# A change to a kernel

A Trainium2 kernel in raw Bass. Each change is traced through the code before it is run; then its result is given, and at the end why.

## The inputs

From the reference program:

~~~python
kernel_name = 'mk_vit_tower_d1_tok_img256_7a7a50'
~~~

The reference program's inputs, by name, type and shape:

~~~text
x: float32 [32, 3, 336, 336]
L0_tok_W: float32 [256, 768]
L0_tok_b: float32 [256]
L0_attn_Wqkv: float32 [256, 1536]
L0_attn_Wout: float32 [512, 256]
L0_attn_bout: float32 [256]
L0_ffn_W_fx: float32 [256, 512]
L0_ffn_b_fx: float32 [512]
L0_ffn_W_x: float32 [256, 512]
L0_ffn_b_x: float32 [512]
L0_ffn_W_slice: float32 [64, 64]
L0_ffn_b_slice: float32 [64]
L0_ffn_W_q: float32 [64, 64]
L0_ffn_W_k: float32 [64, 64]
L0_ffn_W_v: float32 [64, 64]
L0_ffn_W_out: float32 [512, 256]
L0_ffn_b_out: float32 [256]
L0_ffn_temperature: float32 [1, 8, 1, 1]
~~~

## The kernel

This version passes the check below. Parts that the changes do not touch are left out, as marked.

~~~python
import concourse.bass as bass
from concourse import mybir
from contextlib import ExitStack
BATCH, CHANNELS, SIDE, PATCH = 32, 3, 336, 16
GRID = SIDE // PATCH
TOKENS = GRID * GRID
E = 256
PATCH_K = CHANNELS * PATCH * PATCH
HEADS, DH, KNN = 8, 64, 32
SLICES = 64
INNER = HEADS * DH
P = 128
ROWS = 112
NT = 4
NP = ROWS * NT
LAST = TOKENS - (NT - 1) * ROWS
KT = PATCH_K // P
EC = E // P
PAIRS = HEADS // 2
# ... lines 20 to 29 left out
WIDE = NT * P
# ... lines 31 to 44 left out
class Image:
    def __init__(self, reg, off):
        self.reg, self.off = reg, off
    def count(self, per, k):
        c = self.off * per + k
        return c if self.reg is None else self.reg * (2 * per) + c
    def index(self):
        return self.off if self.reg is None else self.reg * 2 + self.off
    def back(self, n):
        return Image(self.reg, self.off - n)
    def exists(self):
        return self.reg is not None or 0 <= self.off < BATCH
    def turn(self):
        return self.off % 2
class Turn(Image):
    SHIFT = {"Z": -2, "A": -1, "B": 0, "F": 1, "G": 2}
    def role(self, name):
        img = Image(self.reg, self.off + self.SHIFT[name])
        return img if img.exists() else None
    def roles(self):
        return [self.role(x) for x in "ZABFG"]
    def before(self):
        return Turn(self.reg, self.off - 1)
class Ring:
    def __init__(self, banks, sems, slots, fills=None):
        self.banks, self.slots, self.sems, self.fills = banks, slots, sems, fills or {}
        self.at = {(kind, k): n for n, (role, kind, k) in enumerate(slots)}
        self.per = {kind: sum(1 for s in slots if s[1] == kind) for _, kind, _ in slots}
    def bank(self, kind, k, turn):
        return self.banks[(self.at[kind, k] + turn.off * len(self.slots)) % len(self.banks)]
    def bank_of(self, kind, k, img):
        return self.bank(kind, k, Turn(img.reg, img.off - Turn.SHIFT[self.slots[self.at[kind, k]][0]]))
    def full_of(self, kind):
        return self.sems[kind][0]
    def free_of(self, kind):
        return self.sems[kind][1]
    def emptied(self, kind, k, turn):
        n, back = self.at[kind, k] - len(self.banks), turn
        for _ in range(3 * len(self.slots)):
            while n < 0:
                n, back = n + len(self.slots), back.before()
            role, other, j = self.slots[n]
            img = back.role(role)
            if img is not None:
                return [self.gone(other, img, j)]
            n -= len(self.banks)
        return []
    def holds(self, kind, img, k):
        f = self.fills.get(kind, 1)
        return self.sems[kind][0], img.count(self.per[kind] * f, (k + 1) * f)
    def gone(self, kind, img, k):
        return self.sems[kind][1], img.count(self.per[kind], k + 1)
def build(nc, xt, wtok, btok, wqkv, wout, bout, wfx, bfx, wxT, bx, wslice, bslice, temp,
# ... lines 98 to 101 left out
    with ctx:
# ... lines 103 to 125 left out
        wqkv_h, wqkv_l = sb("wqkv_h", [P, EC, 3 * INNER], fp16), sb("wqkv_l", [P, EC, 3 * INNER], fp16)
        wout_h, wout_l = sb("wout_h", [P, PAIRS, E], fp16), sb("wout_l", [P, PAIRS, E], fp16)
        wfx_h, wfx_l = sb("wfx_h", [P, EC, INNER], fp16), sb("wfx_l", [P, EC, INNER], fp16)
        wlog_h, wlog_l = sb("wlog_h", [P, EC, INNER], fp16), sb("wlog_l", [P, EC, INNER], fp16)
# ... lines 130 to 132 left out
        wvo_s = sb("wvo_s", [P, PAIRS, E])
        patches = [sb(f"patches{b}", [P, KT, P]) for b in range(2)]
        hX = sb("hX", [P, NT, E])
        hY = [sb(f"hY{b}", [P, NT, E]) for b in range(2)]
        bn1 = sb("bn1", [P, NT, 6])
        mv1 = sb("mv1", [P, NT, 2])
        ve1 = sb("ve1", [P, NT])
        rstd1 = sb("rstd1", [P, NT])
        x2row = sb("x2row", [P, NT])
        z = sb("z", [P, NT, E])
        zT_h = [sb(f"zT_h{b}", [P, EC, WIDE], fp16) for b in range(2)]
        zT_l = [sb(f"zT_l{b}", [P, EC, WIDE], fp16) for b in range(2)]
        x2diag = sb("x2diag", [P, NT, P])
        x2 = sb("x2", [P, NP])
# ... lines 147 to 157 left out
        h2 = sb("h2", [P, NT, E])
        bn2 = sb("bn2", [P, NT, 6])
        mv2 = sb("mv2", [P, NT, 2])
        ve2 = sb("ve2", [P, NT])
        rstd2 = sb("rstd2", [P, NT])
        z2 = z
        u = sb("u", [P, PAIRS, E])
        z2T_h, z2T_l = [u[:, :, :].rearrange("p a b -> p (a b)")[:, n * WIDE:(n + 1) * WIDE].bitcast(fp16)
                        .rearrange("p (c n) -> p c n", c=EC) for n in range(2)]
        fx = sb("fx", [P, NT, PAIRS, P + 1])
# ... lines 168 to 171 left out
        swT = sb("swT", [P, PAIRS, WIDE])
        snorm = sb("snorm", [P, PAIRS])
        token = sb("token", [P, PAIRS, P])
        res = sb("res", [P, NT, E])
        flat = res[:, :, :].rearrange("p a b -> p (a b)")
        tokenT, tokenQ = [flat[:, n * 512:(n + 1) * 512].rearrange("p (c k) -> p c k", c=PAIRS) for n in range(2)]
# ... lines 178 to 181 left out
        attnT = sb("attnT", [P, PAIRS, P])
        flat = attnT[:, :, :].rearrange("p a b -> p (a b)")
        ash, aexp = [flat[:, n * 256:(n + 1) * 256].rearrange("p (c k) -> p c k", c=PAIRS) for n in range(2)]
        mix = sw[:, 0:2, :, :].rearrange("p a b c -> p (a b c)").rearrange("p (c e) -> p c e", c=PAIRS)
        flat = probsT[:, :, :, :].rearrange("p a b c -> p (a b c)").bitcast(fp32)
        wqk_f = flat[:, 0:2048].rearrange("p (c n) -> p c n", c=EC)
        wv_f, wfx_f = [flat[:, n:n + 1024].rearrange("p (c n) -> p c n", c=EC) for n in (2048, 3072)]
        wxT_s, wout2_s, wout_f = [flat[:, n:n + 1024].rearrange("p (c n) -> p c n", c=PAIRS) for n in (4096, 5120, 6144)]
        flat = swT[:, :, :].rearrange("p a b -> p (a b)")
        wlog_f = flat[:, 0:1024].rearrange("p (c n) -> p c n", c=EC)
        bxrep = flat[:, 1024:1536].rearrange("p (c k) -> p c k", c=PAIRS)
        flat = sw[:, :, :, :].rearrange("p a b c -> p (a b c)")
        bslice_s, bfx_s, blog_s = [flat[:, n * 512:(n + 1) * 512] for n in range(3)]
        wslice_s, wqT2_s, wkT2_s, wvT2_s = [flat[:, 1536 + n * P:1536 + (n + 1) * P] for n in range(4)]
        consts += [(wqk_f, wqkv[:, :, 0:2 * INNER]), (wv_f, wqkv[:, :, 2 * INNER:]), (wfx_f, wfx), (wxT_s, wxT),
                   (wout_f, wout), (bslice_s, bslice), (bfx_s, bfx), (wout2_s, wout2), (wslice_s, wslice),
                   (wqT2_s, wqT2), (wkT2_s, wkT2), (wvT2_s, wvT2)]
        def bank(name):
            return ctx.enter_context(nc.psum_tensor(name, [P, 512], fp32))
# ... lines 201 to 221 stand in the diff
        setup_chain = sem("setup_chain")
        setup_pe = sem("setup_pe")
        setup_act = sem("setup_act")
        patches_in = [sem(f"patches_in{n}") for n in range(2)]
        out_stored = sem("out_stored")
        scores_full = [sem(f"scores_full{j}") for j in "XY"]
        scores_free = sem("scores_free")
        exp_done = sem("exp_done")
        rec_ready = sem("rec_ready")
        high_done = sem("high_done")
        normed_done = sem("normed_done")
        low_done = sem("low_done")
# ... lines 234 to 236 left out
        var2_ready = sem("var2_ready")
        rstd1_ready = sem("rstd1_ready")
        rstd2_ready = sem("rstd2_ready")
        z_ready = sem("z_ready")
        z2_ready = sem("z2_ready")
# ... lines 242 to 273 left out
        def two_back(img, s):
            if s >= 2:
                return img, s - 2
            return (img.back(1), s + STEPS - 2) if img.back(1).exists() else (None, None)
        def one_back(img, s):
            if s >= 1:
                return img, s - 1
            return (img.back(1), STEPS - 1) if img.back(1).exists() else (None, None)
# ... lines 282 to 284 left out
        def _(sp):
# ... lines 286 to 289 left out
            def load(G, t):
                prior = (G, t - 2) if t >= 2 else (G.back(1), t + 2)
                if prior[0].exists():
                    sp.wait_ge(*front.holds("tok", *prior))
                    take_wait()
                src = xt[G.index()]
                if t < NT - 1:
                    sp.dma_start(patches[t % 2][:], src[:, :, cols_of(t)]).then_inc(patches_in[t % 2], 16)
                else:
                    for j in range(2):
                        sp.dma_start(patches[t % 2][:, :, j * HALF:(j + 1) * HALF], src[:, :, TAIL0:NP])\
                            .then_inc(patches_in[t % 2], 16)
            def turn_probs(img, s):
                u_, p, t = step_place(s)
                if s % 7 == 0:
                    before = (img, 0) if u_ else (img.back(1), 2)
                elif s % 7 == 3:
                    before = (img, 1) if u_ else (img.back(1), 3)
                else:
                    before = None
                if before is not None and before[0].exists():
                    sp.wait_ge(*rest.holds("pv", *before))
# ... lines 312 to 325 left out
            def store(Z):
                sp.wait_ge(*rest.gone("out", Z, NT - 1))
# ... lines 328 to 332 left out
            def body(turn):
                Z, A, B, F, G = turn.roles()
# ... lines 335 to 365 left out
        def _(pe):
            mm = nc.tensor.matmul
            def take_wait():
                pe.nop(nofuse=True)
            pe.wait_ge(consts_in, 16 * len(consts))
            pe.wait_ge(setup_vec, 2)
            for c in range(EC):
                for p in C4:
                    last = mm(score_banks[c][:, p * P:(p + 1) * P], wxT_s[:, p, c * P:(c + 1) * P],
                              wslice_s, start=True, stop=True)
            for p in C4:
                last = mm(score_banks[2][:, p * P:(p + 1) * P], bxrep[:, p, :], wslice_s,
# ... lines 378 to 384 stand in the diff
            pe.wait_ge(setup_act, 1)
            def split_product(out_, lhs, rhs, first=True, last=True):
                mm(out_, lhs[0], rhs[0], start=first, stop=False)
                mm(out_, lhs[0], rhs[1], start=False, stop=False)
                return mm(out_, lhs[1], rhs[0], start=False, stop=last)
            def empty(ring_, kind, k, turn):
                for sem_, n in ring_.emptied(kind, k, turn):
                    pe.wait_ge(sem_, n)
                return ring_.bank(kind, k, turn)
            def score_step(img, s):
                u_, p, t = step_place(s)
                if s == 0:
                    pe.wait_ge(*front.gone("q", img, 1))
                    pe.wait_ge(*front.gone("k", img, 1))
                if s == 7:
                    pe.wait_ge(*front.gone("q", img, 2))
                    pe.wait_ge(*front.gone("k", img, 2))
                if s == 10:
                    pe.wait_ge(*front.gone("q", img, 3))
                    pe.wait_ge(*front.gone("k", img, 3))
                before, s_ = two_back(img, s)
                if before is not None:
                    pe.wait_ge(scores_free, before.count(TILES, 2 * s_ + 2))
# ... lines 408 to 411 left out
                for n, (q_, k_) in enumerate(products):
                    first, final = n == 0, n == len(products) - 1
                    if p is not None:
                        x = mm(X[:, 0:NP], q_[lo, p, cols_of(t)], k_[lo, p, :], start=first, stop=final)
                        y = mm(Y[:, 0:NP], q_[hi, p, cols_of(t)], k_[hi, p, :], start=first, stop=final)
# ... lines 417 to 419 left out
                    else:
                        for i in range(2):
                            r = slice(i * HALF, (i + 1) * HALF)
                            x = mm(X[r, 0:NP], q_[lo, 2 * u_ + i, TAIL0:NP], k_[lo, 2 * u_ + i, :],
                                   start=first, stop=final)
                            y = mm(Y[r, 0:NP], q_[hi, 2 * u_ + i, TAIL0:NP], k_[hi, 2 * u_ + i, :],
# ... lines 426 to 429 left out
            def pv(turn, img, p):
                s = (2, 6, 9, 13)[p]
                done = {s % 2: s, (s + 1) % 2: s - 1 if p % 2 else s + 1}
                if p == 0:
                    pe.wait_ge(*front.gone("v", img, NT - 1))
# ... lines 435 to 437 left out
                bank_ = empty(rest, "pv", p, turn)
                take_wait()
                products = [(v_h, 0), (v_l, 0), (v_h, 1)]
                for n, (v_, x) in enumerate(products):
                    for m in T4:
                        first, final = n == m == 0, n == len(products) - 1 and m == NT - 1
                        for j in range(2):
                            own = slice(j * DH, (j + 1) * DH)
                            last = mm(bank_[own, 0:NP], v_[:, m, p * P + j * DH:p * P + (j + 1) * DH],
                                      probsT[:, 2 * (p % 2) + j, x * NT + m, :], start=first, stop=final)
                            if final:
                                last.then_inc(rest.full_of("pv"), 1)
            def tok(turn, G, t):
                pe.wait_ge(patches_in[t % 2], G.count(*((32, (16, 32)[t // 2]) if t % 2 == 0 else (48, (16, 48)[t // 2]))))
                bank_ = empty(front, "tok", t, turn)
                for k in range(KT):
                    last = mm(bank_[:, 0:E], patches[t % 2][:, k, :], wtok_s[:, k, :], start=(k == 0),
                              stop=(k == KT - 1))
                last.then_inc(front.full_of("tok"), 1)
            def transposes(turn, ring_, kind, src, c):
                bank_ = empty(ring_, kind, c, turn)
                for t in T4:
                    last = nc.tensor.transpose(bank_[:, cols_of(t)], src[:, t, c * P:(c + 1) * P], identf_s[:])
                last.then_inc(ring_.full_of(kind), 1)
            def z_tr(turn, F, c):
                pe.wait_ge(z_ready, F.count(1, 1))
                transposes(turn, front, "zT", z, c)
            def norms(turn, F):
                pe.wait_ge(x2_placed, F.count(1, 1))
                bank_ = empty(front, "x2", 0, turn)
                mm(bank_[:, 0:NP], width_s[:], x2diag[:, :, :].rearrange("p t n -> p (t n)")[:, 0:NP],
                   start=True, stop=True).then_inc(front.full_of("x2"), 1)
            def gram(turn, F, t):
                h_, l_ = zT_h[F.turn()], zT_l[F.turn()]
                if t == 0:
                    pe.wait_ge(*front.gone("zT", F, EC - 1))
                    take_wait()
                bank_ = empty(front, "gram", t, turn)
                rows = cols_of(t)
                for c in range(EC):
                    split_product(bank_[:, 0:NP], (h_[:, c, rows], l_[:, c, rows]),
                                  (h_[:, c, 0:NP], l_[:, c, 0:NP]), first=(c == 0), last=False)
                if t < NT - 1:
                    last = mm(bank_[:, rows], identb_s[:], diag_s[:], start=False, stop=True)
                else:
                    last = mm(bank_[:, TAIL0:NP], identb_s[:], diag2_s[:], start=False, stop=True)
                last.then_inc(front.full_of("gram"), 1)
            def qk(turn, img, which, p):
# ... lines 486 to 489 left out
                for c in range(EC):
# ... lines 491 to 493 left out
            def vals(turn, B, t):
# ... lines 495 to 497 left out
                for c in range(EC):
# ... lines 499 to 502 left out
            def proj(turn, A, t):
                if t == 0:
                    pe.wait_ge(*rest.gone("pv", A, PAIRS - 1))
                    take_wait()
                bank_ = empty(rest, "proj", t, turn)
                for p in C4:
                    last = split_product(bank_[:, 0:E], (oT_h[:, p, cols_of(t)], oT_l[:, p, cols_of(t)]),
                                         (wout_h[:, p, :], wout_l[:, p, :]), first=(p == 0), last=(p == PAIRS - 1))
                last.then_inc(rest.full_of("proj"), 1)
            def z2_tr(turn, A, c):
                pe.wait_ge(z2_ready, A.count(1, 1))
                transposes(turn, rest, "z2T", z2, c)
            def ffn_in(turn, A, which, w_h, w_l, ones, t):
                if which == "logit" and t == 0:
                    pe.wait_ge(*rest.gone("z2T", A, EC - 1))
# ... lines 518 to 520 left out
                for c in range(EC):
                    split_product(bank_[:, :], (z2T_h[:, c, rows], z2T_l[:, c, rows]),
                                  (w_h[:, c, :], w_l[:, c, :]), first=(c == 0), last=False)
                last = mm(bank_[:, :], ones[:], bias_rows[:], start=False, stop=True)
                last.then_inc(rest.full_of(which), 1)
            def logits(turn, A, t):
                ffn_in(turn, A, "logit", wlog_h, wlog_l, ones_log, t)
            def fxs(turn, A, t):
                ffn_in(turn, A, "fx", wfx_h, wfx_l, ones_fx, t)
            def sw_tr(turn, Z, c):
                pe.wait_ge(sw_ready, Z.count(NT, NT))
                bank_ = empty(rest, "swT", c, turn)
                for t in T4:
                    last = nc.tensor.transpose(bank_[:, cols_of(t)], sw[:, t, 2 * c:2 * c + 2, :], identf_s[:])
                last.then_inc(rest.full_of("swT"), 1)
            def tokens(turn, Z, g):
                if g == 0:
                    pe.wait_ge(sw_ready, Z.count(NT, NT))
                    pe.wait_ge(*rest.gone("fx", Z, NT - 1))
                    take_wait()
                bank_ = empty(rest, "token", g, turn)
                for j in range(2):
                    p = 2 * g + j
                    for t in T4:
                        last = mm(bank_[:, j * (P + 1):(j + 1) * (P + 1)], sw[:, t, 2 * p:2 * p + 2, :],
                                  fx[:, t, p, :], start=(t == 0), stop=(t == NT - 1))
                last.then_inc(rest.full_of("token"), 1)
            def square_tr(turn, src, kind):
                bank_ = empty(rest, kind, 0, turn)
                for p in C4:
                    last = nc.tensor.transpose(bank_[:, p * P:(p + 1) * P], src[:, p, :], identf_s[:])
                last.then_inc(rest.full_of(kind), 1)
            def token_tr(turn, Z):
                pe.wait_ge(*rest.gone("token", Z, 1))
                take_wait()
                square_tr(turn, token, "tokenT")
            def token_q(turn, Z):
                pe.wait_ge(tokenT_whole, Z.count(1, 1))
                bank_ = empty(rest, "tokenQ", 0, turn)
                mm(bank_[:, :], wqk_s[:], tokenT[:, :, :], start=True, stop=True).then_inc(rest.full_of("tokenQ"), 1)
            def token_scores(turn, Z):
                pe.wait_ge(*rest.gone("tokenT", Z, 0))
                pe.wait_ge(*rest.gone("tokenQ", Z, 0))
                bank_ = empty(rest, "s2", 0, turn)
                for p in C4:
                    last = mm(bank_[:, p * SLICES:(p + 1) * SLICES], tokenQ[:, p, :], tokenC[:, p, :],
                              start=True, stop=True)
                last.then_inc(rest.full_of("s2"), 1)
            def paired(turn, kind, lhs, rhs, g):
                bank_ = empty(rest, kind, g, turn)
                for j in range(2):
                    p = 2 * g + j
                    last = mm(bank_[:, j * E:(j + 1) * E], lhs[:, p, :], rhs[:, p, :], start=True, stop=True)
                last.then_inc(rest.full_of(kind), 1)
            def us(turn, Z, g):
# ... lines 576 to 578 left out
                paired(turn, "u", tokenT, wvo_s, g)
            def attn_tr(turn, Z):
                pe.wait_ge(attn_ready, Z.count(1, 1))
                square_tr(turn, attn, "attnT")
            def mixes(turn, Z, g):
                if g == 0:
                    pe.wait_ge(*rest.gone("attnT", Z, 0))
                    pe.wait_ge(*rest.gone("u", Z, 1))
                    take_wait()
                paired(turn, "mix", attnT, u, g)
            def outputs(turn, Z, t):
                if t == 0:
                    pe.wait_ge(*rest.gone("swT", Z, PAIRS - 1))
                    pe.wait_ge(*rest.gone("mix", Z, 1))
                    take_wait()
                bank_ = empty(rest, "out", t, turn)
                for c in C4:
                    last = mm(bank_[:, 0:E], swT[:, c, cols_of(t)], mix[:, c, :], start=(c == 0),
                              stop=(c == PAIRS - 1))
                last.then_inc(rest.full_of("out"), 1)
            def body(turn):
                Z, A, B, F, G = turn.roles()
# ... lines 601 to 615 left out
                if F is not None:
                    norms(turn, F)
                    gram(turn, F, 0)
                    gram(turn, F, 1)
# ... lines 620 to 624 left out
                if A is not None:
                    pv(turn, A, 3)
# ... lines 627 to 656 left out
                if A is not None:
                    proj(turn, A, 0)
                    proj(turn, A, 1)
                    proj(turn, A, 2)
                    proj(turn, A, 3)
                if B is not None:
                    score_step(B, 8)
                    pv(turn, B, 0)
# ... lines 665 to 670 left out
                if F is not None:
                    gram(turn, F, 2)
                    gram(turn, F, 3)
                    qk(turn, F, "k", 0)
                if G is not None:
                    tok(turn, G, 0)
# ... lines 677 to 681 left out
                if B is not None:
                    pv(turn, B, 1)
                if G is not None:
                    tok(turn, G, 1)
# ... lines 686 to 690 left out
                if G is not None:
                    tok(turn, G, 2)
# ... lines 693 to 697 left out
                if G is not None:
                    tok(turn, G, 3)
# ... lines 700 to 712 left out
                if B is not None:
                    pv(turn, B, 2)
            over_images(pe, body)
        @block.scalar
        def _(act):
# ... lines 718 to 733 left out
            def high_probs(B, s):
                act.wait_ge(rec_ready, B.count(STEPS, s + 1))
                before, s_ = two_back(B, s)
                for j in range(2):
                    n = 2 * (s % 2) + j
                    if before is not None:
                        act.wait_ge(turned[n], before.count(LANDED, landed(s_)))
                    take_wait()
                    A_(probs[n][:, 0, 0:NP], sm[n][:], ACT.Copy, scale=rec[:, n:n + 1]).then_inc(high_done, 1)
            def high_out(img, p):
                act.wait_ge(*rest.holds("pv", img, p))
                A_(oT_h[:, p, 0:NP], rest.bank_of("pv", p, img)[:, 0:NP], ACT.Copy).then_inc(o_high, 1)
            def high_z(turn, F, c):
                act.wait_ge(*front.holds("zT", F, c))
                A_(zT_h[F.turn()][:, c, :], front.bank_of("zT", c, F)[:, :], ACT.Copy).then_inc(zT_high, 1)
            def norms(turn, F):
                act.wait_ge(*front.holds("x2", F, 0))
                if F.back(1).exists():
                    act.wait_ge(*front.gone("gram", F.back(1), NT - 1))
                A_(x2[:, 0:TOKENS], front.bank_of("x2", 0, F)[:, 0:TOKENS], ACT.Copy).then_inc(front.free_of("x2"), 1)
            def high_q(img, p):
                act.wait_ge(*front.holds("q", img, p))
                A_(q_h[:, p, :], front.bank_of("q", p, img)[:, 0:NP], ACT.Copy).then_inc(q_high, 1)
            def high_k(img, p):
                act.wait_ge(*front.holds("k", img, p))
                A_(k_h[:, p, :], front.bank_of("k", p, img)[:, 0:NP], ACT.Copy).then_inc(k_high, 1)
            def high_v(turn, img, t):
                act.wait_ge(*front.holds("v", img, t))
                A_(v_h[:, t, :], front.bank_of("v", t, img)[:, :], ACT.Copy).then_inc(v_high, 1)
            def high_z2(turn, A, c):
                act.wait_ge(*rest.holds("z2T", A, c))
                A_(z2T_h[:, c, :], rest.bank_of("z2T", c, A)[:, :], ACT.Copy).then_inc(z2T_high, 1)
            def logit_exp(A, t):
                act.wait_ge(*rest.gone("logit", A, t))
                A_(sw[:, t, :, :], sw[:, t, :, :], ACT.Exp).then_inc(logit_exped, 1)
            def fxs(turn, A, t):
                act.wait_ge(*rest.holds("fx", A, t))
                A_(fx[:, t, :, 0:P], rest.bank_of("fx", t, A)[:, :].rearrange("p (c k) -> p c k", c=PAIRS),
                   ACT.Copy).then_inc(rest.free_of("fx"), 1)
            def sw_cols(turn, Z, c):
                act.wait_ge(*rest.holds("swT", Z, c))
                A_(swT[:, c, :], rest.bank_of("swT", c, Z)[:, :], ACT.Copy).then_inc(rest.free_of("swT"), 1)
            def token_cols(turn, Z):
                if Z.back(1).exists():
                    act.wait_ge(out_stored, Z.back(1).count(32, 32))
                act.wait_ge(*rest.holds("tokenT", Z, 0))
                bank_ = rest.bank_of("tokenT", 0, Z)[:, :].rearrange("p (c k) -> p c k", c=PAIRS)
                A_(tokenT[:, :, :], bank_, ACT.Copy).then_inc(tokenT_whole, 1)
                A_(tokenC[0:DH, :, :], bank_[0:DH, :, 0:SLICES], ACT.Copy)
                A_(tokenC[DH:P, :, :], bank_[DH:P, :, SLICES:P], ACT.Copy).then_inc(rest.free_of("tokenT"), 1)
            def token_q(turn, Z):
                act.wait_ge(*rest.holds("tokenQ", Z, 0))
                A_(tokenQ[:, :, :], rest.bank_of("tokenQ", 0, Z)[:, :].rearrange("p (c k) -> p c k", c=PAIRS),
                   ACT.Copy).then_inc(rest.free_of("tokenQ"), 1)
            def us(turn, Z, g):
                act.wait_ge(*rest.holds("u", Z, g))
                A_(u[:, 2 * g:2 * g + 2, :], rest.bank_of("u", g, Z)[:, :].rearrange("p (c e) -> p c e", c=2),
                   ACT.Copy).then_inc(rest.free_of("u"), 1)
            def mixes(turn, Z, g):
                act.wait_ge(*rest.holds("mix", Z, g))
                A_(mix[:, 2 * g:2 * g + 2, :], rest.bank_of("mix", g, Z)[:, :].rearrange("p (c e) -> p c e", c=2),
                   ACT.Copy).then_inc(rest.free_of("mix"), 1)
            def token_exp(Z):
                act.wait_ge(*rest.gone("s2", Z, 0))
                A_(aexp, ash, ACT.Exp, scale=SCALE).then_inc(attn_exped, 1)
            def attn_cols(turn, Z):
                act.wait_ge(*rest.holds("attnT", Z, 0))
                A_(attnT[:, :, :], rest.bank_of("attnT", 0, Z)[:, :].rearrange("p (c k) -> p c k", c=PAIRS),
                   ACT.Copy).then_inc(rest.free_of("attnT"), 1)
            def body(turn):
                Z, A, B, F, G = turn.roles()
# ... lines 805 to 909 left out
        def _(dve):
# ... lines 911 to 913 left out
            def low_part(dst, x, high):
                return V.tensor_tensor(dst, x, high, ALU.subtract)
            V.memset(width_s[:], float(E))
# ... lines 917 to 922 left out
            V.memset(x2[:, TOKENS:], PAD_X2)
# ... lines 924 to 928 left out
            V.memset(fx[:, :, :, P:P + 1], 1.0)
            V.memset(token[:], 0.0)
# ... lines 931 to 938 left out
            V.tensor_copy(bxrep, bx_s[:, :].unsqueeze(2).to_broadcast([P, PAIRS, P])).then_inc(setup_vec, 1)
            dve.wait_ge(setup_chain, 1)
            V.reciprocal(temp_s[:], temp_s[:]).then_inc(setup_chain, 1)
            dve.wait_ge(setup_vec, 2)
            V.tensor_scalar(diag2_s[:], diag2_s[:], DIAG, None, ALU.mult)
            dve.wait_ge(setup_act, 1)
            low_part(wqkv_l[:, :, 0:2 * INNER], wqk_f, wqkv_h[:, :, 0:2 * INNER])
            low_part(wqkv_l[:, :, 2 * INNER:], wv_f, wqkv_h[:, :, 2 * INNER:])
            low_part(wout_l[:], wout_f, wout_h[:])
            low_part(wfx_l[:], wfx_f, wfx_h[:])
            dve.wait_ge(setup_chain, 2)
            invt = temp_s[:, :].unsqueeze(2).to_broadcast([P, HEADS, SLICES])
# ... lines 951 to 957 stand in the diff
                last = V.tensor_tensor(wlog_f[:, c, :].rearrange("p (h g) -> p h g", h=HEADS),
                                       score_banks[c][:, :].rearrange("p (h g) -> p h g", h=HEADS), invt, ALU.mult)
            last.then_inc(setup_chain, 1)
            dve.wait_ge(setup_chain, 3)
            V.tensor_copy(wlog_h[:], wlog_f).then_inc(setup_chain, 1)
            V.tensor_tensor(blog_s.rearrange("p (h g) -> p h g", h=HEADS),
                            blog_s.rearrange("p (h g) -> p h g", h=HEADS), invt, ALU.mult).then_inc(setup_chain, 1)
            dve.wait_ge(setup_chain, 5)
            V.tensor_copy(bias_rows[DH:DH + 1, :], blog_s[0:1, :]).then_inc(setup_chain, 1)
            low_part(wlog_l[:], wlog_f, wlog_h[:])
            low_part(bias_rows[32:33, :], bfx_s[0:1, :], bias_rows[0:1, :])
            dve.wait_ge(setup_chain, 6)
            low_part(bias_rows[96:97, :], blog_s[0:1, :], bias_rows[DH:DH + 1, :]).then_inc(setup_vec, 1)
            dve.wait_ge(setup_vec, 3)
            def row_minima(B, s):
                t = step_place(s)[2]
                before, s_ = two_back(B, s)
# ... lines 975 to 978 left out
                for j in range(2):
                    n = 2 * (s % 2) + j
                    if before is not None:
                        dve.wait_ge(high_done, before.count(TILES, 2 * s_ + j + 1))
                        dve.wait_ge(normed_done, before.count(TILES, 2 * s_ + j + 1))
# ... lines 984 to 992 left out
            def low_out(img, p):
                dve.wait_ge(o_high, img.count(PAIRS, p + 1))
                low_part(oT_l[:, p, 0:NP], rest.bank_of("pv", p, img)[:, 0:NP], oT_h[:, p, 0:NP])\
                    .then_inc(rest.free_of("pv"), 1)
            def low_z(turn, F, c):
                dve.wait_ge(zT_high, F.count(EC, c + 1))
                low_part(zT_l[F.turn()][:, c, :], front.bank_of("zT", c, F)[:, :], zT_h[F.turn()][:, c, :])\
                    .then_inc(front.free_of("zT"), 1)
            def low_z2(turn, A, c):
                dve.wait_ge(z2T_high, A.count(EC, c + 1))
                low_part(z2T_l[:, c, :], rest.bank_of("z2T", c, A)[:, :], z2T_h[:, c, :])\
                    .then_inc(rest.free_of("z2T"), 1)
# ... lines 1005 to 1016 left out
            def tok(turn, G, t):
                if t == 0 and G.back(1).exists():
                    dve.wait_ge(h_biased, G.back(1).count(1, 1))
                dve.wait_ge(*front.holds("tok", G, t))
                V.tensor_tensor(hX[:, t, :], front.bank_of("tok", t, G)[:, 0:E], btok_s[:], ALU.add)\
                 .then_inc(front.free_of("tok"), 1)
                dve.wait_ge(*front.gone("tok", G, t))
                V.bn_stats(bn1[:, t, :], hX[:, t, :]).then_inc(stats1_done, 1)
            def tok_moments(G):
                if G.back(1).exists():
                    dve.wait_ge(x2_placed, G.back(1).count(1, 1))
                dve.wait_ge(stats1_done, G.count(NT, NT))
                take_wait()
# ... lines 1030 to 1037 stand in the diff
                                                  op1=ALU.mult)
                last.then_inc(dst_sem, 1)
            def gram(turn, F, t):
                if t == 0:
                    dve.wait_ge(*front.gone("x2", F, 0))
                    if F.back(1).exists():
                        dve.wait_ge(mask_ready, F.back(1).count(2, 2))
                if t == 2:
                    dve.wait_ge(mask_ready, F.count(2, 1))
                dve.wait_ge(*front.holds("gram", F, t))
                V.scalar_tensor_tensor(out=score[:, t % 2, :], in0=front.bank_of("gram", t, F)[:, 0:NP],
                                       scalar=2.0, in1=x2[:], op0=ALU.mult, op1=ALU.subtract)\
                 .then_inc(front.free_of("gram"), 1)
            KNN_STEPS = 2 * (KNN // 8)
            def neighbours(img, g, r):
                if r == 0:
                    dve.wait_ge(*front.gone("gram", img, 2 * g + 1))
# ... lines 1055 to 1058 left out
                    if r % 2 == 0:
                        V.max(out=top8[:, i, :], in_=score[:, i, :]).then_inc(knn_step, 1)
                    else:
                        V.match_replace(out=score[:, i, :], in_to_replace=top8[:, i, :],
                                        in_values=score[:, i, :], imm_value=TAKEN).then_inc(knn_step, 1)
            def masks(img, g):
                for i in range(2):
                    dve.wait_ge(knn_step, img.count(4 * KNN_STEPS, 2 * (g * KNN_STEPS + KNN_STEPS - 1) + i + 1))
                    last = V.scalar_tensor_tensor(out=mask[img.turn()][:, 2 * g + i, :], in0=score[:, i, :],
                                                  scalar=TAKEN_BELOW, in1=off_s[:].to_broadcast([P, NP]),
                                                  op0=ALU.is_gt, op1=ALU.mult)
                last.then_inc(mask_ready, 1)
# ... lines 1071 to 1077 stand in the diff
                for t in ts:
# ... lines 1079 to 1084 stand in the diff
                    last = V.bn_aggr(mv2[:, t, :], bn2[:, t, :])
# ... lines 1086 to 1091 stand in the diff
                    dve.wait_ge(*rest.holds("logit", A, t))
                    V.tensor_reduce(lmax[:, t, :], banks[t], AX, ALU.max).then_inc(lmax_ready, 1)
                for t in ts:
                    dve.wait_ge(lmax_ready, A.count(NT, t + 1))
                    V.tensor_tensor(sw[:, t, :, :], banks[t], wide(lmax, t), ALU.subtract)\
                     .then_inc(rest.free_of("logit"), 1)
            def logit_sums(A, ts):
                for t in ts:
                    dve.wait_ge(logit_exped, A.count(NT, t + 1))
                    V.tensor_reduce(lsum[:, t, :], sw[:, t, :, :], AX, ALU.add).then_inc(lsum_ready, 1)
                for t in ts:
                    dve.wait_ge(lsum_ready, A.count(NT, t + 1))
                    rows = slice(0, P if t < NT - 1 else LIVE)
                    V.reciprocal(lrec[rows, t, :], lsum[rows, t, :]).then_inc(lrec_ready, 1)
            def tokens(turn, Z):
                for g in range(2):
                    dve.wait_ge(*rest.holds("token", Z, g))
                    bank_ = rest.bank_of("token", g, Z)[:, 0:2 * (P + 1)].rearrange("p (c k) -> p c k", c=2)
# ... lines 1110 to 1115 left out
                for g in range(2):
                    bank_ = rest.bank_of("token", g, Z)[:, 0:2 * (P + 1)].rearrange("p (c k) -> p c k", c=2)
                    n = snorm[:, 2 * g:2 * g + 2]
                    dve.wait_ge(token_step, Z.count(7, g + 3))
                    for j in range(2):
                        a = slice(j * DH, (j + 1) * DH)
                        last = V.tensor_tensor(token[a, 2 * g:2 * g + 2, a], bank_[a, :, a],
                                               n[a, :].unsqueeze(2).to_broadcast([DH, 2, DH]), ALU.mult)
                    last.then_inc(rest.free_of("token"), 1)
            def token_shift(turn, Z):
                dve.wait_ge(*rest.holds("s2", Z, 0))
                bank_ = rest.bank_of("s2", 0, Z)[:, 0:PAIRS * SLICES].rearrange("p (c k) -> p c k", c=PAIRS)
                V.tensor_reduce(amax[:, :], bank_, AX, ALU.max).then_inc(token_step, 1)
                dve.wait_ge(token_step, Z.count(7, 5))
                V.tensor_tensor(ash, bank_, amax[:, :].unsqueeze(2).to_broadcast([P, PAIRS, SLICES]),
                                ALU.subtract).then_inc(rest.free_of("s2"), 1)
# ... lines 1132 to 1142 left out
            def outputs(turn, Z, ts):
                if ts[0] == 0:
                    dve.wait_ge(h2_biased, Z.count(1, 1))
                for t in ts:
                    dve.wait_ge(*rest.holds("out", Z, t))
                    V.tensor_tensor(res[:, t, :], rest.bank_of("out", t, Z)[:, 0:E], h2[:, t, :],
                                    ALU.add).then_inc(rest.free_of("out"), 1)
            def body(turn):
                Z, A, B, F, G = turn.roles()
# ... lines 1152 to 1166 left out
                if F is not None:
                    gram(turn, F, 0)
                    gram(turn, F, 1)
# ... lines 1170 to 1215 left out
                if A is not None:
                    proj(turn, A, [0, 1])
                if B is not None:
                    recips(B, 6)
                    row_minima(B, 7)
                if A is not None:
                    proj(turn, A, [2, 3])
                    proj_moments(A)
                if B is not None:
                    low_out(B, 0)
                    low_q(B, 3)
                    low_k(B, 3)
# ... lines 1228 to 1234 stand in the diff
                    gram(turn, F, 3)
                if B is not None:
                    recips(B, 8)
                    row_minima(B, 9)
                if F is not None:
                    neighbours(F, 1, 0)
                    neighbours(F, 1, 1)
                    low_k(F, 0)
                if A is not None:
                    low_z2(turn, A, 0)
                    low_z2(turn, A, 1)
                if G is not None:
                    tok(turn, G, 0)
# ... lines 1248 to 1253 left out
                if G is not None:
                    tok(turn, G, 1)
# ... lines 1256 to 1264 left out
                if G is not None:
                    tok(turn, G, 2)
# ... lines 1267 to 1271 left out
                if G is not None:
                    tok(turn, G, 3)
                if A is not None:
                    logit_sums(A, [2, 3])
                if F is not None:
                    neighbours(F, 1, 4)
                if G is not None:
                    tok_moments(G)
                if B is not None:
                    recips(B, 12)
                    row_minima(B, 13)
                if F is not None:
                    low_q(F, 1)
# ... lines 1285 to 1291 stand in the diff
        @block.gpsimd
        def _(pool):
            G_ = nc.gpsimd
            def take_wait():
                pool.nop(nofuse=True)
            pool.wait_ge(setup_vec, 3)
            pool.wait_ge(consts_in, 16 * len(consts))
            def low_probs(img, s):
                pool.wait_ge(rec_ready, img.count(STEPS, s + 1))
                before, s_ = one_back(img, s)
                for j in range(2):
                    n = 2 * (s % 2) + j
                    if before is not None:
                        pool.wait_ge(low_done, before.count(TILES, 2 * s_ + j + 1))
# ... lines 1306 to 1314 left out
            def root(step_sem, img, var_sem, mv, ve, rstd, rstd_sem, per):
                pool.wait_ge(var_sem, img.count(1, 1))
                G_.tensor_tensor(ve[:], mv[:, :, 1], eps_s[:], ALU.add).then_inc(step_sem, 1)
                pool.wait_ge(step_sem, img.count(per, 1))
                G_.tensor_tensor(rstd[:], ve[:], half_s[:], ALU.pow).then_inc(rstd_sem, 1)
            def squares(G):
                pool.wait_ge(rstd1_ready, G.count(1, 1))
                G_.tensor_tensor(x2row[:], rstd1[:], rstd1[:], ALU.mult).then_inc(pool_root1_step, 1)
                pool.wait_ge(pool_root1_step, G.count(3, 2))
                G_.tensor_tensor(x2row[:], x2row[:], mv1[:, :, 1], ALU.mult).then_inc(pool_root1_step, 1)
                pool.wait_ge(pool_root1_step, G.count(3, 3))
                if G.back(1).exists():
                    pool.wait_ge(*front.holds("x2", G.back(1), 0))
                G_.tensor_tensor(x2diag[:], identf_s[:].unsqueeze(1).to_broadcast([P, NT, P]),
                                 x2row[:].unsqueeze(2).to_broadcast([P, NT, P]), ALU.mult).then_inc(x2_placed, 1)
            def bias_h(F):
                pool.wait_ge(z_ready, F.count(1, 1))
                if F.back(2).exists():
                    pool.wait_ge(*rest.gone("proj", F.back(2), NT - 1))
                G_.tensor_tensor(hY[F.turn()][:], hX[:], bout_s[:].unsqueeze(1).to_broadcast([P, NT, E]), ALU.add)\
                  .then_inc(h_biased, 1)
            def bias_h2(A):
                pool.wait_ge(z2_ready, A.count(1, 1))
                G_.tensor_tensor(h2[:], h2[:], bout2_s[:].unsqueeze(1).to_broadcast([P, NT, E]), ALU.add)\
# ... lines 1339 to 1344 left out
            def body(turn):
                Z, A, B, F, G = turn.roles()
# ... lines 1347 to 1356 left out
                if A is not None:
                    root(pool_root2_step, A, var2_ready, mv2, ve2, rstd2, rstd2_ready, 1)
# ... lines 1359 to 1373 left out
                if G is not None:
                    root(pool_root1_step, G, var1_ready, mv1, ve1, rstd1, rstd1_ready, 3)
# ... lines 1376 to 1383 left out
def kernel(**inputs):
# ... lines 1385 to 1438 left out
    out = nc.dram_tensor("out", (BATCH, TOKENS, E), mybir.dt.float32, kind="ExternalOutput").ap()
# ... lines 1440 to 1442 left out
~~~

## The check

Each version is built for the chip and then run in the instruction-level simulator with its race detector on. The run must end, and the outputs must be finite and agree with the reference within bounds. A version can fail by a data race, a semaphore race, a deadlock, NaN or inf, wrong values, a read of memory that it has not written, or a refusal by the build. The simulator fills memory that was never written with NaN and refuses most reads of bytes that still belong to an earlier tile.

## Change 1, to the kernel above

~~~diff
--- before.py
+++ after.py
@@ -201,21 +201,19 @@
         def pair_of_sems(slots):
             return {kind: (sem(f"{kind}_full"), sem(f"{kind}_free")) for kind in dict.fromkeys(s[1] for s in slots)}
         T4, C4 = range(NT), range(PAIRS)
-        front_slots = [("F", "zT", 0), ("F", "zT", 1), ("F", "x2", 0), ("F", "gram", 0), ("F", "gram", 1),
-                       ("B", "q", 2), ("B", "v", 0), ("B", "k", 2), ("B", "v", 1), ("B", "v", 2), ("B", "v", 3),
-                       ("B", "q", 3), ("B", "k", 3), ("F", "q", 0), ("F", "gram", 2), ("F", "gram", 3),
-                       ("F", "k", 0), ("G", "tok", 0), ("G", "tok", 1), ("G", "tok", 2), ("G", "tok", 3),
-                       ("F", "q", 1), ("F", "k", 1)]
-        rest_slots = [("Z", "swT", 0), ("Z", "swT", 1), ("Z", "swT", 2), ("Z", "swT", 3), ("Z", "token", 0),
-                       ("Z", "token", 1), ("Z", "tokenT", 0), ("A", "pv", 3), ("Z", "tokenQ", 0), ("Z", "s2", 0),
-                       ("Z", "u", 0), ("Z", "u", 1), ("Z", "attnT", 0), ("Z", "mix", 0), ("Z", "mix", 1),
+        work_slots = [("Z", "swT", 0), ("Z", "swT", 1), ("Z", "swT", 2), ("Z", "swT", 3), ("F", "zT", 0),
+                       ("F", "zT", 1), ("Z", "token", 0), ("Z", "token", 1), ("F", "x2", 0), ("F", "gram", 0),
+                       ("F", "gram", 1), ("Z", "tokenT", 0), ("B", "q", 2), ("A", "pv", 3), ("Z", "tokenQ", 0),
+                       ("B", "v", 0), ("Z", "s2", 0), ("Z", "u", 0), ("Z", "u", 1), ("B", "k", 2), ("B", "v", 1),
+                       ("B", "v", 2), ("Z", "attnT", 0), ("B", "v", 3), ("Z", "mix", 0), ("Z", "mix", 1),
                        ("Z", "out", 0), ("Z", "out", 1), ("Z", "out", 2), ("Z", "out", 3), ("A", "proj", 0),
-                       ("A", "proj", 1), ("A", "proj", 2), ("A", "proj", 3), ("B", "pv", 0), ("A", "z2T", 0),
-                       ("A", "z2T", 1), ("B", "pv", 1), ("A", "logit", 0), ("A", "logit", 1), ("A", "logit", 2),
-                       ("A", "logit", 3), ("A", "fx", 0), ("A", "fx", 1), ("A", "fx", 2), ("A", "fx", 3),
-                       ("B", "pv", 2)]
-        front = Ring([bank(f"front{n}") for n in range(2)], pair_of_sems(front_slots), front_slots)
-        rest = Ring([bank(f"rest{n}") for n in range(2)], pair_of_sems(rest_slots), rest_slots, fills={"pv": 2})
+                       ("A", "proj", 1), ("A", "proj", 2), ("A", "proj", 3), ("B", "pv", 0), ("B", "q", 3),
+                       ("B", "k", 3), ("F", "q", 0), ("F", "gram", 2), ("F", "gram", 3), ("F", "k", 0),
+                       ("G", "tok", 0), ("A", "z2T", 0), ("A", "z2T", 1), ("B", "pv", 1), ("G", "tok", 1),
+                       ("A", "logit", 0), ("A", "logit", 1), ("G", "tok", 2), ("A", "logit", 2), ("A", "logit", 3),
+                       ("G", "tok", 3), ("F", "q", 1), ("F", "k", 1), ("A", "fx", 0), ("A", "fx", 1), ("A", "fx", 2),
+                       ("A", "fx", 3), ("B", "pv", 2), ("Z", "none", 0)]
+        front = rest = Ring([bank(f"work{n}") for n in range(4)], pair_of_sems(work_slots), work_slots, fills={"pv": 2})
         score_banks = [bank(f"scores{n}") for n in range(4)]
         consts_in = sem("consts_in")
         setup_vec = sem("setup_vec")
@@ -378,7 +376,7 @@
                           start=True, stop=True)
             mm(front.banks[0][:, 0:P], wqT2_s, wkT2_s, start=True, stop=True)
             for p in C4:
-                last = mm(rest.banks[p // 2][:, (p % 2) * E:(p % 2 + 1) * E], wvT2_s, wout2_s[:, p, :],
+                last = mm(rest.banks[1 + p // 2][:, (p % 2) * E:(p % 2 + 1) * E], wvT2_s, wout2_s[:, p, :],
                           start=True, stop=True)
             last.then_inc(setup_pe, 1)
             pe.wait_ge(setup_vec, 3)
@@ -951,7 +949,7 @@
             dve.wait_ge(setup_pe, 1)
             V.tensor_copy(wqk_s[:], front.banks[0][:, 0:P])
             for g in range(2):
-                V.tensor_copy(wvo_s[:, 2 * g:2 * g + 2, :], rest.banks[g][:, :].rearrange("p (c e) -> p c e", c=2))
+                V.tensor_copy(wvo_s[:, 2 * g:2 * g + 2, :], rest.banks[1 + g][:, :].rearrange("p (c e) -> p c e", c=2))
             V.tensor_tensor(blog_s, score_banks[2][:, :], bslice_s, ALU.add)
             V.tensor_copy(bias_rows[0:1, :], bfx_s[0:1, :])
             for c in range(EC):
@@ -1030,8 +1028,10 @@
                 for t in T4:
                     last = V.bn_aggr(mv1[:, t, :], bn1[:, t, :])
                 last.then_inc(var1_ready, 1)
-            def normed(img, src, mv, dst, rstd, rstd_sem, dst_sem):
+            def normed(img, src, mv, dst, rstd, rstd_sem, dst_sem, unread):
                 dve.wait_ge(rstd_sem, img.count(1, 1))
+                if unread is not None:
+                    dve.wait_ge(*unread)
                 for t in T4:
                     last = V.scalar_tensor_tensor(out=dst[:, t, :], in0=src[:, t, :], scalar=mv[:, t, 0:1],
                                                   in1=rstd[:, t:t + 1].to_broadcast([P, E]), op0=ALU.subtract,
@@ -1071,7 +1071,11 @@
             def proj(turn, A, ts):
                 if ts[0] == 0:
                     dve.wait_ge(h_biased, A.count(1, 1))
+                    if A.back(1).exists():
+                        dve.wait_ge(var2_ready, A.back(1).count(1, 1))
                 for t in ts:
+                    if A.back(1).exists():
+                        dve.wait_ge(*rest.gone("out", A.back(1), t))
                     dve.wait_ge(*rest.holds("proj", A, t))
                     V.tensor_tensor(h2[:, t, :], rest.bank_of("proj", t, A)[:, 0:E], hY[A.turn()][:, t, :],
                                     ALU.add).then_inc(rest.free_of("proj"), 1)
@@ -1079,6 +1083,8 @@
                     dve.wait_ge(*rest.gone("proj", A, t))
                     V.bn_stats(bn2[:, t, :], h2[:, t, :]).then_inc(stats2_done, 1)
             def proj_moments(A):
+                if A.back(1).exists():
+                    dve.wait_ge(z2_ready, A.back(1).count(1, 1))
                 dve.wait_ge(stats2_done, A.count(NT, NT))
                 take_wait()
                 for t in T4:
@@ -1086,6 +1092,14 @@
                 last.then_inc(var2_ready, 1)
             def wide(x, t):
                 return x[:, t, :].unsqueeze(2).to_broadcast([P, HEADS, SLICES])
+            def normed1(G):
+                before = G.back(3)
+                normed(G, hX, mv1, z, rstd1, rstd1_ready, z_ready,
+                       rest.holds("z2T", before, EC - 1) if before.exists() else None)
+            def normed2(A):
+                after = A.back(-2)
+                normed(A, h2, mv2, z2, rstd2, rstd2_ready, z2_ready,
+                       front.holds("zT", after, EC - 1) if after.exists() else None)
             def logits(turn, A, ts):
                 banks = {t: rest.bank_of("logit", t, A)[:, :].rearrange("p (h g) -> p h g", h=HEADS) for t in ts}
                 for t in ts:
@@ -1228,7 +1242,7 @@
                     recips(B, 7)
                     row_minima(B, 8)
                 if A is not None:
-                    normed(A, h2, mv2, z2, rstd2, rstd2_ready, z2_ready)
+                    normed2(A)
                 if F is not None:
                     low_q(F, 0)
                     gram(turn, F, 2)
@@ -1285,7 +1299,7 @@
                     low_k(F, 1)
                     neighbours(F, 1, 5)
                 if G is not None:
-                    normed(G, hX, mv1, z, rstd1, rstd1_ready, z_ready)
+                    normed1(G)
                 if B is not None:
                     recips(B, 13)
             over_images(dve, body)
~~~

### Trace

Step 1. Inventory in diff order.
- Hunk 1 replaces `front_slots` and `rest_slots` by one `work_slots`, makes `front = rest = Ring(...)` over four banks `work0..3`, and adds a slot `("Z", "none", 0)`. It touches PSUM banks and every full/free semaphore, and adds `none_full` and `none_free`.
- Hunk 2 moves the PE setup product for `wvo_s` to `rest.banks[1 + p // 2]`.
- Hunk 3 makes the DVE copy read `rest.banks[1 + g]`.
- Hunk 4 gives `normed` an argument `unread` and a wait on it.
- Hunk 5 adds, in DVE `proj`, waits on `var2_ready` and on the free semaphore of `out` for the previous image.
- Hunk 6 adds a wait on `z2_ready` in `proj_moments`.
- Hunk 7 adds `normed1` and `normed2`, with waits on the full semaphores of `z2T` and `zT`.
- Hunks 8 and 9 replace the two calls of `normed`.

Step 2. Slot count and banks. By rows of the new list the running count is 5, 10, 15, 21, 26, 31, 36, 41, 46, 51, 57, 60. `swT 0..3` sit at 0..3, `zT 0` at 4, `pv 2` at 58, `none` at 59. `bank` takes `(at + turn.off * 60) % 4`, and 60 is a multiple of 4, so each slot keeps its bank in every turn: `swT 3` and `none` are both in bank 3. With the filler the loop form, whose register part is left out of `bank`, stays consistent. PSUM is 4 work banks and 4 score banks, 8 of 2 KiB, as before.

Step 3. Do the per-kind counts survive the merge? `per` counts slots of a kind: q 4, k 4, v 4, pv 4, gram 4, tok 4, swT 4, proj 4, out 4, logit 4, fx 4, zT 2, z2T 2, token 2, u 2, mix 2, x2, tokenT, tokenQ, s2 and attnT 1 each. These are the former figures, and no kind stood in both old rings. `fills={"pv": 2}` matches the two increments of PE `pv`. `holds` and `gone` thus give the former thresholds, and `per["none"]` is 1.

Step 4. Setup banks. PE writes `front.banks[0]` for the `wqk` product, and with `1 + p // 2` writes banks 1, 1, 2, 2 for p = 0..3. DVE reads bank 0 and banks 1 and 2 after `dve.wait_ge(setup_pe, 1)`. With the aliased ring the old index 0 would have overwritten `wqk`; the new index avoids it. PE then holds at `pe.wait_ge(setup_vec, 3)`, which DVE increments for the third time after a chain of semaphores following those copies. The printed chain covers the copies: `setup_chain` values are raised by later DVE instructions and waited for.

Step 5. The ordinary predecessor wait. Take `proj 0` at 30: n = 26, `("Z", "out", 0)`, so PE waits for `out_free` at Z's count(4, 1). DVE `outputs` increments `rest.free_of("out")`. PE issues `outputs` before `proj` in the slot order. This shape works where the predecessor kind has a consumer that increments its free semaphore.

Step 6. Does every slot have such a consumer? Question for the new kind `none`. `pair_of_sems` builds `(none_full, none_free)` for it. `Ring.emptied` is printed in full and is unchanged:
`role, other, j = self.slots[n]`, `img = back.role(role)`, `if img is not None: return [self.gone(other, img, j)]`.
It skips a slot only when its image does not exist. It makes no test of the kind.

The slot four positions later than 59 is 3 of the next turn. `sw_tr(turn, Z, 3)` calls `empty(rest, "swT", 3, turn)`, so n = 3 - 4 = -1, then `n + 60` = 59 and `back = back.before()`.

Run it by turn offset:
- Offset 2: Z = image 0. `back` has offset 1, and its Z is 1 - 2 = -1, not existing, so `role` gives None. Then n = 55, slot `("A", "fx", 1)` (fx 0 is at 54), with A = 1 - 1 = 0, which exists. The wait is `fx_free` at 0 * 4 + 2 = 2, and ACT `fxs` of image 0 raises it in the prior turn. This one is met.
- Offset 3: Z = image 1. `back` has offset 2, Z = image 0, which exists. The result is `gone("none", image 0, 0)` = (`none_free`, 0 * 1 + 0 + 1) = (`none_free`, 1).
- A middle turn, offset 10: Z = 8, back Z = 7, wait `none_free` >= 8.
- Last Z, image 31: back Z = 30, wait `none_free` >= 31.
In register form `exists()` is always true and the count is reg * 2 + offset part, so the same wait is emitted.

Step 7. Can anything raise `none_free`? Increments go through `.then_inc(rest.free_of("..."), 1)` with a named kind, or through `front.free_of`. The only occurrence of `"none"` in the diff is the slot itself. Unchanged left-out lines belonged to a kernel where `"none"` was no kind, so naming it there would have raised a KeyError in `sems`. `over_images` is left out; the printed lines give it no knowledge of this kind. The semaphore stays at 0, and `pe.wait_ge(sem_, n)` with n = 1 is never satisfied.

Step 8. What follows on the chip's queues. PE executes its stream in order, so nothing after that wait issues. ACT `sw_cols(turn, Z, 3)` waits for `swT_full` at 1 * 4 + 4 = 8, which never comes. DVE and SP then stop at waits on PE products, `outputs` and `store` of image 1 among them. No other engine's progress can release PE, since none writes `none_free`.

Step 9. The remaining waits. `normed1(G)`: G is offset + 2 and `G.back(3)` is A of the same turn, so `z2T_full` at count(2, 2) is raised by PE `z2_tr` of A, which precedes the end of the turn. It protects `z`, shared as `z2`. `normed2(A)`: `A.back(-2)` is F, and `zT_full` of F is raised near the turn's start, before z2 overwrites it. DVE `proj` waits for `out_free` of `A.back(1)`, which is Z of the same turn; the DVE calls of `outputs` are in left-out lines, though the slot order puts out before proj. `var2_ready` and `z2_ready` of `A.back(1)` come from DVE itself one turn earlier. None of these is blocked by itself in the printed lines.

Step 10. Could another fault come first? Turns at offsets -2 to 2 use real predecessors only: `none` of a turn whose Z is missing is skipped. The bank guards there rest on free semaphores with live consumers, and no unguarded new access shows in the printed lines. The build gains two semaphores and no operand of a new form.

Step 11. Weighing. The wait on `none_free` >= 1 before `swT 3` of image 1 is certain on every schedule, and no increment exists for it. A race in the earlier turns through a lost transitive order is only possible. The forecast is a hang of PE in the turn that first has Z = 1, with the other engines stopping behind it.

Verdict before the run: it deadlocks (chance of passing: 5 in 100).

### Result

The version deadlocked.

~~~text
DeadlockException: Deadlock detected!
simulate(): machine quiescent with 15 timeline(s) still parked — deadlock:
  The program has branches, so an instruction said to be still to come may never run.
  Core 0: PE is stuck at I-2995 (Matmult, kernel.py:532): none_free (Sem143) is 0 and must be >= 1. Nothing found on this core adds to it.
  Core 0: SP is stuck at I-465 (EventSemaphore, just before kernel.py:316): low_done (Sem159) is 84 and must be >= 85. PL I-13851 (TensorTensor, kernel.py:1327) adds 1 on each pass of its loop, and PL is stuck in that loop at I-13861; 141 more instructions would add to it.
  Core 0: ACT is stuck at I-7433 (Activation, kernel.py:773): swT_full (Sem100) is 7 and must be >= 8. PE I-2974 (Matmult, kernel.py:532) adds 1 on each pass of its loop, and PE is stuck in that loop at I-2995;
~~~

## Trying a fix

Steps 6 and 7 found this fault: the message's `none_free` at 0 with 1 required is PE's wait before `swT` 3 of image 1, and ACT's `swT_full` at 7 of 8 follows. The repair must make `emptied` look past the filler slot to the bank's last real tenant.

~~~diff
--- before.py
+++ after.py
@@ -86,5 +86,5 @@
             role, other, j = self.slots[n]
             img = back.role(role)
-            if img is not None:
+            if img is not None and other != "none":
                 return [self.gone(other, img, j)]
             n -= len(self.banks)
~~~

Slot 59 is now passed over, so `swT` 3 goes on to slot 55, `fx` 1 in the same bank 3, whose free semaphore ACT raises in the turn before. The filler still keeps the length at 60 and the banks fixed. The remaining risk is a fault that the stop at image 1 hid: a race that the merged ring opened, or an order of consumers in left-out lines that blocks a merged slot. Neither shows in print, so a pass is likely. Chance of passing: 88 in 100.

The patched version passed the check.

The run confirms that passing over the filler removes the wait that nothing could satisfy, and no second fault showed behind it; the patched version was not run on a chip. The patch cures the fault: `swT` 3 now waits for the real product that last held its bank. It gives up no part of the change: the merged ring, its four banks and the added waits stay. The printed code shows no other place to mend.

## Why change 1 failed

The rule that decides the case comes from the code and the message: a wait for a count needs an increment that can reach it. Before the change, every slot of `front_slots` and `rest_slots` was a real product whose kind had a free semaphore that a consumer raised. It was therefore enough that `emptied` skipped only slots whose image does not exist.

A chip would hang as well; the Trainium skill on debugging hangs lists unsatisfiable semaphore waits as a cause. That was not run.

The trace in hindsight. The forecast was right. Steps 6 and 7 decided it, and they hold.

Step 8 is false where it says "DVE and SP then stop at waits on PE products". The message shows SP at `low_done`, 84 against 85, a semaphore that Pool raises.

Step 4's third `setup_vec` increment, step 7's absence of `none` in unseen lines, and step 9's place of the DVE `outputs` calls rested on left-out lines. The message settles step 7. The added waits of step 9 remain in the patched version, which passed, so they do not block there.

To carry over. When a ring of PSUM banks gains a filler slot to even out its length, follow the lookup for the slot one bank count later and check that some instruction increments the filler's free semaphore or that the lookup skips it.
